# A change to a kernel

A Trainium2 kernel in raw Bass. Each change is traced through the code before it is run; then its result is given, and at the end why.

## The inputs

The reference program's inputs, by name, type and shape:

~~~text
x: float32 [2, 1024, 256]
ctx_1024: float32 [2, 154, 256]
fside_Bx16xSxS2_0: float32 [2, 16, 1024, 154]
mask_Bx16xSxS2_bk1: bool [2, 16, 1024, 154]
L0_attn_W_to: float32 [128, 256]
L0_attn_log_decay: float32 [64]
L0_attn_frequencies: float32 [64]
L0_attn_W_from: float32 [256, 128]
L0_attn_ln1_g: float32 [256]
L0_attn_ln1_b: float32 [256]
L0_attn_ln3_g: float32 [256]
L0_attn_ln3_b: float32 [256]
L0_attn_W_ffn1: float32 [1024, 256]
L0_attn_b_ffn1: float32 [1024]
L0_attn_W_ffn2: float32 [256, 1024]
L0_attn_b_ffn2: float32 [256]
L0_xattn_Wq: float32 [256, 256]
L0_xattn_bq: float32 [256]
L0_xattn_Wk: float32 [256, 256]
L0_xattn_bk: float32 [256]
L0_xattn_Wv: float32 [256, 256]
L0_xattn_bv: float32 [256]
L0_xattn_Wo: float32 [256, 256]
L0_xattn_bo: float32 [256]
L0_ffn_w1: float32 [1024, 256]
L0_ffn_conv_w: float32 [1024, 1, 3]
L0_ffn_conv_b: float32 [1024]
L0_ffn_w2: float32 [256, 1024]
L1_attn_Q: float32 [64, 256, 16]
L1_attn_K: float32 [64, 256, 16]
L1_attn_V: float32 [64, 256, 16]
L1_attn_W: float32 [256, 64, 16]
L1_xattn_q_weights: float32 [256, 16, 64]
L1_xattn_k_weights: float32 [256, 16, 64]
L1_xattn_v_weights: float32 [256, 16, 64]
L1_xattn_g_weights: float32 [256, 16, 64]
L1_xattn_g_bias: float32 [16, 64]
L1_xattn_o_weights: float32 [16, 64, 256]
L1_xattn_o_bias: float32 [256]
L1_ffn_w_gate: float32 [768, 256]
L1_ffn_w_up: float32 [768, 256]
L1_ffn_w_down: float32 [256, 768]
~~~

## The kernel

This version passes the check below. Parts that the changes do not touch are left out, as marked.

~~~python
from contextlib import ExitStack
import numpy as np
import concourse.bass as bass
from concourse import mybir
F32 = mybir.dt.float32
F32R = mybir.dt.float32r
BF16 = mybir.dt.bfloat16
U8 = mybir.dt.uint8
ALU = mybir.AluOpType
ACT = mybir.ActivationFunctionType
AX = mybir.AxisListType
P = 128
B, S, D = 2, 1024, 256
N = B * S
NT = N // P
BT = S // P
DC = D // P
S2 = 154
H = 16
# ... lines 20 to 22 left out
ENGINES = ("pe", "act", "dve", "pool", "sp")
CREDIT = 256
class Token:
    def __init__(self, stage, eng, idx, lag=0):
        self.stage, self.eng, self.idx, self.lag = stage, eng, idx, lag
    def back(self, lag=1):
        return Token(self.stage, self.eng, self.idx, lag)
# ... lines 30 to 35 stand in the diff
        self.queue = {e: [] for e in ENGINES}
        self.signals = dict.fromkeys(ENGINES, 0)
        prog.stages.append(self)
        self.debug = {}
    def step(self, eng, fn, *waits, mark=None):
        self.queue[eng].append((waits, fn, None, mark))
        self.signals[eng] += 1
        return Token(self, eng, self.signals[eng])
    def join(self):
        for e in ENGINES:
            self.queue[e].append((dict(self.signals), None, None, "join"))
    def group(self, name):
        return Group(self.prog.sem(name), self)
    def dma(self, eng, group, fn, *waits):
        group.count += 1
        self.queue[eng].append((waits, fn, group, None))
    def pe(self, fn, *w):
        return self.step("pe", fn, *w)
    def act(self, fn, *w):
        return self.step("act", fn, *w)
    def dve(self, fn, *w, mark=None):
# ... lines 57 to 62 stand in the diff
        self.progress = {e: self.sem("progress_" + e) for e in ENGINES}
        self.alone = {e: self.sem("alone_" + e) for e in ENGINES}
    def sem(self, name):
        self.names += 1
        return self.ctx.enter_context(self.nc.semaphore(f"{name}_{self.names}"))
    def emit(self):
        base = dict.fromkeys(ENGINES, CREDIT)
        for s in self.stages:
# ... lines 71 to 73 left out
            s.end = dict(base)
# ... lines 75 to 78 left out
    def run(self, name, eng):
        eng.sem_inc(self.progress[name], CREDIT)
        before = None
        for s in self.stages:
            if before is not None:
                for other in ENGINES:
                    if before.end[other] > CREDIT:
                        eng.wait_ge(self.progress[other], before.end[other])
# ... lines 87 to 94 left out
    def body(self, name, eng, s, i):
        waited = {}
        held = False
        if s.n > 1 and s.fence:
            for other in ENGINES:
                if s.signals[other]:
                    eng.wait_ge(self.progress[other], s.base[other] + i * s.signals[other])
                    if name == "sp":
                        eng.sem_inc(self.alone[name], 1)
            eng.sem_inc(self.alone[name], 1)
        for waits, fn, group, mark in s.queue[name]:
            if mark == "join":
                for other in ENGINES:
                    if waits[other]:
                        eng.wait_ge(self.progress[other], s.base[other] + i * s.signals[other] + waits[other])
                        if name == "sp" and s.n > 1:
                            eng.sem_inc(self.alone[name], 1)
                if s.n > 1:
                    eng.sem_inc(self.alone[name], 1)
# ... lines 114 to 119 stand in the diff
                    value = 16 * w.count * ((i + 1) if here else w.stage.n)
                    if waited.get(id(w)):
                        continue
                    waited[id(w)] = True
                    held = held or here
                    eng.wait_ge(w.sem, value)
                    continue
                here = w.stage is s
                key = (w.eng, w.lag, here)
                at = w.idx if here else w.stage.base[w.eng] + (w.stage.n - 1) * w.stage.signals[w.eng] + w.idx
                if waited.get(key, -1) >= at:
                    continue
                waited[key] = at
                if here:
                    assert w.lag <= 0 or s.base[w.eng] > s.signals[w.eng] * w.lag
                    at = s.base[w.eng] + (i - w.lag) * s.signals[w.eng] + w.idx
                    held = True
                eng.wait_ge(self.progress[w.eng], at)
                if name == "sp" and here and s.n > 1:
                    eng.sem_inc(self.alone[name], 1)
            if held and s.n > 1 and (name in ("pool", "sp") or mark == "alone"):
                eng.sem_inc(self.alone[name], 1)
            held = False
            last = fn(eng, i)
            s.debug[name] = last
            if group is None:
                last.then_inc(self.progress[name], 1)
            else:
                last.then_inc(group.sem, 16)
def build(nc, a, out):
    ctx = ExitStack()
    with ctx:
        ctx.enter_context(nc.allow_non_contiguous_dma(reason="small vectors, read as columns"))
        pr = Program(nc, ctx)
# ... lines 154 to 157 left out
        def cols(t, start, n):
            return t[:, bass.ds(start, n)]
        PS = ctx.enter_context(nc.psum_tensor("PS", [P, 8, 512], F32))
        X = sb("X", [P, NT * D])
        XT = sb("XT", [P, DC, N])
        ident = sb("ident", [P, P])
# ... lines 164 to 167 left out
        xs = sb("xs", [P, D])
        st6 = sb("st6", [P, 6])
        mv = sb("mv", [P, 2])
        rstd = sb("rstd", [P, 2])
# ... lines 172 to 182 left out
        def flip(st, src, dst, waits=(), banks=(6, 7), split=4):
# ... lines 184 to 186 left out
            last = None
            for n, k in enumerate(range(0, len(src), split)):
# ... lines 189 to 192 left out
                def tr(e, i, part=part, ps=ps, width=width):
                    for q, x in enumerate(part):
                        m = e.transpose(ps[0:width, q * P:q * P + x.shape[0]], x, idn[0:x.shape[0], 0:x.shape[0]])
                    return m
                t = st.pe(tr, *waits, read.get(bank))
                d = dst[n]
                cp = (lambda e, i, d=d, ps=ps, m=len(part), w=width: e.copy(d, ps[0:w, 0:m * P])) if n % 2 else \
                     (lambda e, i, d=d, ps=ps, m=len(part), w=width: e.tensor_copy(d, ps[0:w, 0:m * P]))
                read[bank] = st.act(cp, t) if n % 2 else st.dve(cp, t)
                last = (last or []) + [read[bank]]
            return last
        def stats(st, src, t):
            t = st.dve(lambda e, i: e.bn_stats(st6[:, :], src), t)
# ... lines 206 to 223 stand in the diff
            W2T = sb("W2T", [P, 8, D], scope=sc)
            wtT = sb("wtT", [P, DC, P], scope=sc)
            wfT = sb("wfT", [P, D], scope=sc)
            vr = sb("vr", [P, S], scope=sc)
            vi = sb("vi", [P, S], scope=sc)
# ... lines 229 to 272 left out
            def affine_flip(st, t, tile, g, dst):
                t = stats(st, r[:, :], t)
                t = st.dve(lambda e, i: e.tensor_scalar(xs[:, :], r[:, :], mv[:, 0:1], rstd[:, 1:2], ALU.subtract, ALU.mult), t)
                def tr(e, i):
                    for c in range(DC):
                        m = e.transpose(PS[:, 7, c * P:(c + 1) * P], xs[:, c * P:(c + 1) * P], ident[:, :])
                    return m
# ... lines 280 to 301 left out
            C = 64
            W = 6 * (C + 1)
# ... lines 304 to 307 left out
            first = sq[:, 0, :].rearrange("p (t k) -> p t k", k=6)
            second = sq[:, 1, :].rearrange("p (t k) -> p t k", k=6)
# ... lines 310 to 338 left out
            free, made = [None] * 3, []
            for k in range(8):
                def mm(e, i, k=k):
                    for c in range(DC):
                        m = e.matmul(PS[:, k % 3, :], W1T[:, c, k * P:(k + 1) * P], XT[:, c, bass.ds(i * 512, 512)], start=c == 0, stop=c == DC - 1)
                    return m
                t = st.pe(mm, free[k % 3])
                free[k % 3] = st.act(lambda e, i, k=k: e.activation(hT[:, k, :], PS[:, k % 3, :], ACT.Gelu, bias=b1c[:, k:k + 1]), t)
            made = free[7 % 3]
            t = None
            for q in range(4):
                def mm(e, i, q=q):
                    for k in range(8):
                        m = e.matmul(PS[:, 4, 0:D], hT[:, k, q * P:(q + 1) * P], W2T[:, k, :], start=k == 0, stop=k == 7)
                    return m
                t = st.pe(mm, made, t)
# ... lines 355 to 361 stand in the diff
            cm = sb("cm", [P, B, D], scope=lo)
            ct = sb("ct", [P, B, D], scope=lo)
            st = Stage(pr, "context")
            g = st.group("load_context")
            st.dma("sp", g, lambda e, i: e.dma_start(cm[:, :, :], a["ctx_1024"][:, 0:P, :].rearrange("b k d -> k b d")))
            st.dma("sp", g, lambda e, i: e.dma_start(ct[0:KT, :, :], a["ctx_1024"][:, P:S2, :].rearrange("b k d -> k b d")))
            flip(st, [cm[:, b, c * P:(c + 1) * P] for b in range(B) for c in range(DC)],
                 [ctxT[:, :, b * S2:b * S2 + P] for b in range(B)], (g,), banks=(6, 7), split=2)
            def tails(e, i):
                for b in range(B):
                    for c in range(DC):
                        m = e.transpose(PS[:, 5, (b * DC + c) * 32:(b * DC + c) * 32 + KT], ct[0:KT, b, c * P:(c + 1) * P], ident[0:KT, 0:KT])
# ... lines 374 to 378 left out
        def cross(name, dv, WQ, WK, WV, WO, load, qcol, kcol, vrow, orow, gate=None, bias=None, mask=None, qscale=1.0):
            hp = P // dv
            M = H // hp
            with ExitStack() as sc:
                kT = sb(name + "kT", [P, S2], scope=sc)
                Kbd = sb(name + "Kbd", [P, M, hp * S2], scope=sc)
                Vm = sb(name + "Vm", [P, H, P], scope=sc)
                nvt = 4 if dv == 16 else 8
                Vt = sb(name + "Vt", [P, nvt, P], scope=sc)
                hm = sb(name + "hm", [P, hp], scope=sc)
                qT = sb(name + "qT", [P, M, P], scope=sc)
                sS = sb(name + "S", [P, H, S2], scope=sc)
                nm = sb(name + "nm", [P, H], scope=sc)
                sm = sb(name + "sm", [P, H], scope=sc)
                rl = sb(name + "rl", [P, H], scope=sc)
                Pm = sb(name + "Pm", [P, H, P], scope=sc)
                Pt = sb(name + "Pt", [P, H, 32], scope=sc)
                PT = sb(name + "PT", [P, 20, P], scope=sc)
                yT = sb(name + "yT", [P, M, P], scope=sc)
                if gate:
                    gT = sb(name + "gT", [P, M, P], scope=sc)
                if bias is not None:
                    bs = sb(name + "bs", [P, H, S2], scope=sc)
                    mk = sb(name + "mk", [P, H, S2], U8, scope=sc)
# ... lines 403 to 405 left out
                def batch(b):
# ... lines 407 to 410 left out
                    for m in range(M):
                        def mm(e, i, m=m, b=b):
# ... lines 413 to 423 left out
                    for k in range(0, E, 512):
# ... lines 425 to 435 left out
                        h0 = k // dv
                        for j in range(hp):
                            n = nh // hp
                            dst = Vm[:, h0 + j:h0 + nh:hp, j * dv:(j + 1) * dv]
                            src = PS[:, bank, 0:w].rearrange("p (m j v) -> p m j v", j=hp, v=dv)[:, :, j, :]
                            if vrow is None:
                                st.dve(lambda e, i, dst=dst, src=src: e.tensor_copy(dst, src), t, zv)
                            else:
                                vb = vrow[:, 0:w].rearrange("p (m j v) -> p m j v", j=hp, v=dv)[:, :, j, :]
                                st.dve(lambda e, i, dst=dst, src=src, vb=vb: e.tensor_tensor(dst, src, vb, ALU.add), t, zv)
                        for h in range(h0, h0 + nh):
                            blk = h // 4 if dv == 16 else h // hp
                            j = h % 4
                            dst = Vt[32 * j:32 * j + KT, blk, (h % hp) * dv:(h % hp + 1) * dv]
                            src = PS[0:KT, bank + 1, (h - h0) * dv:(h - h0 + 1) * dv]
                            if vrow is None:
                                st.act(lambda e, i, dst=dst, src=src: e.copy(dst, src), t, zt)
# ... lines 453 to 562 stand in the diff
            wT = {k: sb("x0" + k + "T", [P, DC, D], scope=sc) for k in ("Wq", "Wk", "Wv", "Wo")}
            raw = {k: sb("x0" + k, [P, DC, D], scope=sc) for k in ("Wq", "Wk", "Wv", "Wo")}
            colv = sb("x0col", [P, 6], scope=sc)
            bvr = sb("x0bv", [P, D], scope=sc)
            bor = sb("x0bo", [P, D], scope=sc)
            st = Stage(pr, "cross attention 0 weights")
            g = st.group("load_cross0")
            for k in raw:
                st.dma("sp", g, lambda e, i, k=k: e.dma_start(raw[k][:, :, :], a["L0_xattn_" + k].rearrange("(c p) d -> p c d", p=P)))
            st.dma("act", g, lambda e, i: e.dma_start(bvr[:, :], rows(a["L0_xattn_bv"])))
            st.dma("act", g, lambda e, i: e.dma_start(bor[:, :], rows(a["L0_xattn_bo"])))
            st.dma("act", g, lambda e, i: e.dma_start(colv[:, 0:2], a["L0_xattn_bq"].rearrange("(c p) -> p c", p=P)))
# ... lines 575 to 641 left out
                def tr(e, i):
                    for c in range(DC):
                        m = e.transpose(PS[:, 6, 0:P].bitcast(BF16)[:, c * P:(c + 1) * P], xi[:, c * P:(c + 1) * P], identb[:, :])
                    return m
# ... lines 646 to 676 left out
                def tile(q, t, tprev):
                    qs = slice(q * P, (q + 1) * P)
                    def tr(e, i, qs=qs):
                        for k in range(EC):
                            m = e.transpose(PS[:, k // 4, (k % 4) * P:(k % 4 + 1) * P], hs[:, k, qs], ident[:, :])
                        return m
                    t = st.pe(tr, t, tprev)
                    t = st.dve(lambda e, i: e.tensor_reduce(am[:, :], PS[:, 0:2, :], AX.XY, ALU.max, apply_absolute_value=True), t)
                    ts, td = row_scale(st, t, s5[:, q, :], am[:, :], wsc[:, 3:4], 0, None)
                    t = spread(st, ts, s5[:, q, 2:3], 5)
                    t = st.act(lambda e, i: e.copy(rsb[:, :], PS[:, 5, 0:P]), t)
                    t = st.dve(lambda e, i, qs=qs: e.tensor_tensor(hm_[:, :, :], hs[:, :, qs], bass.AP(rsb, 0, [[P, P], [0, EC], [1, P]]), ALU.mult), t)
                    t = st.dve(lambda e, i: e.tensor_scalar(hq[:, :, :], hm_[:, :, :], MAGIC, MAGIC, ALU.add, ALU.subtract), t)
                    def mm(e, i):
                        for k in range(EC):
                            m = e.matmul(PS[:, 4, 0:D], hq[:, k, :], w2i[:, k, :], start=k == 0, stop=k == EC - 1)
                        return m
                    t = st.pe(mm, t)
                    T = lambda i, b=b, q=q: i * 4 + q + b * BT
                    t = st.dve(lambda e, i, q=q, T=T: e.scalar_tensor_tensor(r[:, :], PS[:, 4, 0:D], s5[:, q, 3:4], cols(X, T(i) * D, D), ALU.mult, ALU.add), t)
                    return norm(st, t, T)
# ... lines 698 to 703 left out
        HP = H // 2
        def causal_attention(sc):
            YT = sb("YT", [P, HP, S], scope=sc)
# ... lines 707 to 719 left out
            with ExitStack() as inner:
# ... lines 721 to 733 left out
                        def tr(e, i):
                            for q in range(8):
                                m = e.transpose(PS[:, bank, q * 64:(q + 1) * 64], v[:, hf * 8 + q, c * P:(c + 1) * P], ident[0:64, 0:64])
                            return m
# ... lines 738 to 788 left out
                    def project(k, blk):
                        bank = bank_()
                        sl = slice(blk * 512, (blk + 1) * 512)
                        def mm(e, i):
                            for c in range(DC):
                                m = e.matmul(PS[:, bank, :], wp[:, k, c, :], XT[:, c, b * S + blk * 512:b * S + (blk + 1) * 512], start=c == 0, stop=c == DC - 1)
                            return m
                        t = carry["projected"] = st.pe(mm, tw[k], free[bank])
                        if k == 2:
                            free[bank] = done["v", blk] = st.act(lambda e, i: e.copy(vT[:, sl], PS[:, bank, :]), t, carry.get("turned"))
                            return
                        for h in range(2):
                            src = PS[h * 64:h * 64 + 64, bank, :]
                            if k == 0:
                                for half in range(2):
                                    th = st.act(lambda e, i, h=h, half=half, src=src: e.copy(u["qhi"][half * 64:half * 64 + 64, h, sl], src), t, read)
                                free[bank] = done["q", blk] = st.dve(lambda e, i, h=h, src=src: e.tensor_tensor(
                                    u["q2"][0:64, h, sl], src, u["qhi"][h * 64:h * 64 + 64, h, sl].bitcast(F32), ALU.subtract), th, read)
                            else:
                                th = st.act(lambda e, i, h=h, src=src: e.copy(u["khl"][0:64, h, sl], src), t, read)
                                th = st.act(lambda e, i, h=h, src=src: e.copy(u["k2"][0:64, h, sl], src), t, read)
                                free[bank] = done["k", blk] = st.dve(lambda e, i, h=h, src=src: e.tensor_tensor(
                                    u["khl"][64:P, h, sl], src, u["khl"][0:64, h, sl].bitcast(F32), ALU.subtract), th, read)
                    def values_(hf):
                        bank = bank_()
                        def tr(e, i):
                            for q in range(4):
                                m = e.transpose(PS[:, bank, q * P:(q + 1) * P], vT[:, (hf * 4 + q) * P:(hf * 4 + q + 1) * P], ident[:, :])
                            return m
# ... lines 818 to 845 left out
                def attend(st, b, pair, u, carry):
# ... lines 847 to 852 left out
                    def scores(qb, j, n):
                        c0 = max(0, (j - 4 * qb) * P)
                        q0, q1 = qb * 512 + c0, (qb + 1) * 512
                        for h in range(2):
                            adder = (st.pool, st.dve)[h]
                            bank, slot = 2 * (n % 2) + h, 2 * (n % 3) + h
                            o = slice(c0, 512)
                            def mm(e, i, h=h, bank=bank):
                                diag = j >= 4 * qb
                                e.matmul(PS[:, bank, o], u["khl"][:, h, j * P:(j + 1) * P], u["qhi"][:, h, q0:q1], start=True, stop=False, skip_group_check=True)
                                m = e.matmul(PS[:, bank, o], u["k2"][:, h, j * P:(j + 1) * P], u["q2"][:, h, q0:q1], start=False, stop=not diag, skip_group_check=True)
                                if diag:
                                    m = e.matmul(PS[:, bank, c0:c0 + P], identb[:, :], mkq[:, :], start=False, stop=True, skip_group_check=True)
                                return m
                            t = st.pe(mm, free[bank], *ready)
                            t = free[bank] = held[h] = st.act(lambda e, i, bank=bank, slot=slot: e.activation(px[:, slot, o], PS[:, bank, o], ACT.Exp, scale=1.0 / 256), t, *used[slot])
                            dst, src = sp_[:, qb, h, o], px[:, slot, o]
                            used[slot] = []
                        return [held[0], held[1]]
# ... lines 872 to 887 left out
                    def values(qb, j, n, ts, first):
                        c0 = max(0, (j - 4 * qb) * P)
                        def mm(e, i):
                            for h in range(2):
                                m = e.matmul(PS[h * 64:(h + 1) * 64, 4, c0:512], u["V"][:, j, h * 64:(h + 1) * 64], px[:, 2 * (n % 3) + h, c0:512],
                                             start=j == 0, stop=j == 4 * qb + 3, skip_group_check=True)
                            return m
                        t = st.pe(mm, *ts, first)
                        for h in range(2):
                            used[2 * (n % 3) + h].append(t)
                        return t
                    state = {"n": carry.get("n", 0), "y": carry.get("y")}
                    waiting = []
                    def turn(qb, j):
                        ts = scores(qb, j, state["n"])
                        if waiting:
                            add(*waiting[-1])
                        waiting.append((qb, j, state["n"], ts))
                        if len(waiting) > 2:
                            values(*waiting.pop(0), state["y"])
                        state["n"] += 1
                    def close(qb):
                        add(*waiting[-1])
                        while waiting:
                            ty = values(*waiting.pop(0), state["y"])
                        def mm(e, i):
# ... lines 914 to 917 left out
                        dst = lambda i: YT[:, bass.ds(pair(i), 1), qb * 512:(qb + 1) * 512].rearrange("p o q -> p (o q)")
# ... lines 919 to 921 left out
                        pieces = []
                        def invert(c):
                            pieces.append(st.dve(lambda e, i: e.reciprocal(rc[:, c * P:(c + 1) * P], PS[:, 5, c * P:(c + 1) * P]), t, carry.get("rc") if c == 0 else None))
                        def finish():
                            invert(3)
                            carry["l"] = pieces[-1]
                            carry["rc"] = st.pool(lambda e, i: e.tensor_tensor(dst(i), dst(i), rc[:, :], ALU.mult), pieces[-1], y)
                        y = state["y"]
                        carry["later"] += [lambda c=c: invert(c) for c in range(3)] + [finish]
                        carry["read" + u["name"]] = ty
                        carry["n"] = state["n"]
                    out_ = []
                    for qb in range(2):
# ... lines 935 to 965 stand in the diff
        with ExitStack() as sc:
            causal_attention(sc)
        def cross_attention_1(sc):
            w = {k: sb("x1" + k, [P, DC, H * 64], scope=sc) for k in "qkvg"}
            wo = sb("x1o", [P, HP, D], scope=sc)
            gcol = sb("x1gb", [P, HP], scope=sc)
            bor = sb("x1bo", [P, D], scope=sc)
            st = Stage(pr, "cross attention 1 weights")
            g = st.group("load_cross1")
            for k in w:
                st.dma("sp", g, lambda e, i, k=k: e.dma_start(w[k][:, :, :], a[f"L1_xattn_{k}_weights"].rearrange("(c p) h e -> p c (h e)", p=P)))
            st.dma("sp", g, lambda e, i: e.dma_start(wo[:, :, :], a["L1_xattn_o_weights"].rearrange("(m j) v o -> (j v) m o", j=2)))
# ... lines 978 to 980 left out
            cross("x1", 64, lambda c, m: w["q"][:, c, m * P:(m + 1) * P], lambda c, m: w["k"][:, c, m * P:(m + 1) * P],
                  lambda c, k, n: w["v"][:, c, k:k + n], lambda m: wo[:, m, :], None, None, None, None, bor,
                  gate=(lambda c, m: w["g"][:, c, m * P:(m + 1) * P], gcol),
                  bias=a["fside_Bx16xSxS2_0"], mask=a["mask_Bx16xSxS2_bk1"], qscale=0.125)
        with ExitStack() as sc:
            cross_attention_1(sc)
        IC = 6
        QMAX = 32767.0
        def swiglu_network(sc):
            wT = {k: sb(f"f{k}T", [P, DC, IC * P], scope=sc) for k in ("gate", "up")}
# ... lines 991 to 1044 left out
            free = [None] * 4
            n = 0
            for s, k, dst in ((0, "up", U), (1, "gate", G)):
                for m in range(IC):
                    bank = n % 4
                    def mm(e, i, k=k, m=m, bank=bank):
# ... lines 1051 to 1057 left out
                tm = st.dve(lambda e, i, s=s: e.tensor_reduce(mx[:, 12 + s:13 + s], mx[:, s * IC:(s + 1) * IC], AX.X, ALU.max), free[bank])
# ... lines 1059 to 1077 left out
            st = Stage(pr, "product", N // 512)
# ... lines 1079 to 1081 left out
            st = Stage(pr, "step of product")
            step_of(4, None, st)
            oq = sb("oq", [P, IC, P], scope=sc)
            st = Stage(pr, "down and last norm", NT)
            t = quantise(st, 4, lambda i: G[:, :, bass.ds(i * P, P)], lambda i: oq[:, :, :], None)
            def mm(e, i):
                for m in range(IC):
                    x = e.matmul(PS[:, 0, 0:D], oq[:, m, :], wdT[:, m, :], start=m == 0, stop=m == IC - 1)
# ... lines 1090 to 1096 stand in the diff
        with ExitStack() as sc:
            swiglu_network(sc)
        pr.emit()
_INS = ["x", "ctx_1024", "fside_Bx16xSxS2_0", "mask_Bx16xSxS2_bk1", "L0_attn_W_to", "L0_attn_log_decay",
        "L0_attn_frequencies", "L0_attn_W_from", "L0_attn_ln1_g", "L0_attn_ln1_b", "L0_attn_ln3_g", "L0_attn_ln3_b",
        "L0_attn_W_ffn1", "L0_attn_b_ffn1", "L0_attn_W_ffn2", "L0_attn_b_ffn2", "L0_xattn_Wq", "L0_xattn_bq",
# ... lines 1103 to 1126 left out
~~~

## The check

Each version is built for the chip and then run in the instruction-level simulator with its race detector on. The run must end, and the outputs must be finite and agree with the reference within bounds. A version can fail by a data race, a semaphore race, a deadlock, NaN or inf, wrong values, a read of memory that it has not written, or a refusal by the build. The simulator fills memory that was never written with NaN and refuses most reads of bytes that still belong to an earlier tile. The race detector takes semaphore waits and drains, with what follows from them, as order. Queue order serves between TensorE's matmuls and transposes, except in the row-tile case below; on another engine it does not order a compute instruction's write after an earlier compute instruction's read, whatever the distance. It also counts as data races, when nothing orders them, two engines on one PSUM bank and 32-partition quadrant, reads included; two matmuls from different row tiles of one tiling mode into one bank and quadrant; and two Pool instructions in which different Q7 cores both read or both write the same 16 partitions, the cores being counted from each operand's start partition. A wait on an engine's compute instruction covers its earlier compute instructions. Most reads of SBUF or PSUM bytes last written under another tensor's name are refused, padding included.

## Change 1, to the kernel above

~~~diff
--- before.py
+++ after.py
@@ -30,6 +30,9 @@
 class Group:
     def __init__(self, sem, stage):
         self.sem, self.stage, self.count = sem, stage, 0
+class Arrival:
+    def __init__(self, group, count):
+        self.sem, self.count = group.sem, count
 class Stage:
     def __init__(self, prog, name, n=1, fence=True):
         self.prog, self.name, self.n, self.fence = prog, name, n, fence
@@ -57,6 +60,18 @@
         return self.step("dve", fn, *w, mark=mark)
     def pool(self, fn, *w):
         return self.step("pool", fn, *w)
+def weave(first, second, spare=0, later=()):
+    n, m = len(first), len(second)
+    i = k = 0
+    while i < n or k < m:
+        if k >= m or (i < n and i * m <= k * (n - spare)):
+            first[i]()
+            i += 1
+        else:
+            second[k]()
+            k += 1
+        if later:
+            later.pop(0)()
 class Program:
     def __init__(self, nc, ctx):
         self.nc, self.ctx, self.stages, self.names = nc, ctx, [], 0
@@ -114,6 +129,10 @@
                 continue
             for w in waits:
                 if w is None:
+                    continue
+                if isinstance(w, Arrival):
+                    eng.wait_ge(w.sem, 16 * w.count(i))
+                    held = held or s.n > 1
                     continue
                 if isinstance(w, Group):
                     here = w.stage is s
@@ -206,18 +225,25 @@
             t = st.dve(lambda e, i: e.bn_aggr(mv[:, :], st6[:, :]), t, mark="alone")
             t = st.pool(lambda e, i: e.tensor_scalar(rstd[:, 0:1], mv[:, 1:2], 1e-5, None, ALU.add), t)
             return st.pool(lambda e, i: e.tensor_tensor(rstd[:, 1:2], rstd[:, 0:1], neghalf[:, :], ALU.pow), t)
-        def norm(st, t, tile, keep=True, after=None):
-            t = stats(st, r[:, :], t)
-            t = st.dve(lambda e, i: e.tensor_scalar(xs[:, :], r[:, :], mv[:, 0:1], rstd[:, 1:2], ALU.subtract, ALU.mult), t)
-            if not keep:
-                return t
-            st.pool(lambda e, i: e.tensor_copy(cols(X, tile(i) * D, D), xs[:, :]), t)
-            def tr(e, i):
-                for c in range(DC):
-                    m = e.transpose(PS[:, 7, c * P:(c + 1) * P], xs[:, c * P:(c + 1) * P], ident[:, :])
-                return m
-            t = st.pe(tr, t)
-            return st.act(lambda e, i: e.copy(XT[:, :, bass.ds(tile(i) * P, P)], PS[:, 7, 0:D].rearrange("p (c q) -> p c q", c=DC)), t)
+        def norm_steps(st, t, tile):
+            held = {}
+            def scale():
+                s = stats(st, r[:, :], t() if callable(t) else t)
+                held["t"] = s = st.dve(lambda e, i: e.tensor_scalar(xs[:, :], r[:, :], mv[:, 0:1], rstd[:, 1:2], ALU.subtract, ALU.mult), s)
+                st.pool(lambda e, i: e.tensor_copy(cols(X, tile(i) * D, D), xs[:, :]), s)
+            def turn():
+                def tr(e, i):
+                    for c in range(DC):
+                        m = e.transpose(PS[:, 7, c * P:(c + 1) * P], xs[:, c * P:(c + 1) * P], ident[:, :])
+                    return m
+                s = st.pe(tr, held["t"])
+                held["end"] = st.act(lambda e, i: e.copy(XT[:, :, bass.ds(tile(i) * P, P)], PS[:, 7, 0:D].rearrange("p (c q) -> p c q", c=DC)), s)
+            return scale, turn, held
+        def norm(st, t, tile):
+            scale, turn, held = norm_steps(st, t, tile)
+            scale()
+            turn()
+            return held["end"]
         sc = ExitStack()
         with sc:
             W1T = sb("W1T", [P, DC, 4 * D], scope=sc)
@@ -355,7 +381,6 @@
                 tx = st.pool(lambda e, i, q=q: e.tensor_tensor(cols(X, (i * 4 + q) * D, D), cols(X, (i * 4 + q) * D, D), b2s[:, :], ALU.add), t)
                 t = st.dve(lambda e, i, q=q: e.scalar_tensor_tensor(r[:, :], PS[:, 4, 0:D], 0.1, cols(X, (i * 4 + q) * D, D), ALU.mult, ALU.add), t, tx)
                 t = norm(st, t, lambda i, q=q: i * 4 + q)
-        NC = 1 + 0
         KT = S2 - P
         ctxT = sb("ctxT", [P, DC, B * S2])
         with ExitStack() as lo:
@@ -453,110 +478,140 @@
                             else:
                                 vb = vrow[0:KT, h * dv:(h + 1) * dv]
                                 st.dve(lambda e, i, dst=dst, src=src, vb=vb: e.tensor_tensor(dst, src, vb, ALU.add), t, zt)
-                    st = Stage(pr, name + " attention", BT)
-                    T = lambda i, b=b: i + b * BT
-                    if bias is not None:
-                        g1 = st.group(name + "_bias")
-                        st.dma("sp", g1, lambda e, i, b=b: e.dma_start(bs[:, :, :], bias[b, :, bass.ds(i * P, P), :].rearrange("h q k -> q h k")))
-                        g2 = st.group(name + "_mask")
-                        st.dma("sp", g2, lambda e, i, b=b: e.dma_start(mk[:, :, :], mask[b, :, bass.ds(i * P, P), :].rearrange("h q k -> q h k")))
-                    def proj(W, dst, half, evac, free):
-                        bank = (0, 6)[half]
-                        ms = list(range(half * 4, min(M, half * 4 + 4)))
+                    arrived = {}
+                    def fetch(st, tile, group, *waits):
+                        st.dma("sp", group, lambda e, i: e.dma_start(bs[:, :, :], bias[b, :, bass.ds(tile(i) * P, P), :].rearrange("h q k -> q h k")), *waits)
+                        st.dma("sp", group, lambda e, i: e.dma_start(mk[:, :, :], mask[b, :, bass.ds(tile(i) * P, P), :].rearrange("h q k -> q h k")), *waits)
+                    halves = range((M + 3) // 4)
+                    def project(st, tile, W, dst, hf, bank, evac, *waits):
+                        ms = list(range(hf * 4, min(M, hf * 4 + 4)))
                         def mm(e, i):
                             for q, m in enumerate(ms):
                                 for c in range(DC):
-                                    x = e.matmul(PS[:, bank, q * P:(q + 1) * P], W(c, m), XT[:, c, bass.ds(T(i) * P, P)], start=c == 0, stop=c == DC - 1)
+                                    x = e.matmul(PS[:, bank, q * P:(q + 1) * P], W(c, m), XT[:, c, bass.ds((tile(i) + b * BT) * P, P)], start=c == 0, stop=c == DC - 1)
                             return x
-                        t = st.pe(mm, free)
+                        t = st.pe(mm, *waits)
                         for q, m in enumerate(ms):
                             r_ = st.act(lambda e, i, q=q, m=m: evac(e, dst[:, m, :], PS[:, bank, q * P:(q + 1) * P], m), t)
                         return r_
-                    halves = range((M + 3) // 4)
-                    if qcol is None:
-                        ev = lambda e, d, s, m: e.mul(d, s, qscale)
+                    def probabilities(st, tile, carry, ready=None, after=None):
+                        tq, free, last = {}, [None] * 3, {}
+                        if qcol is None:
+                            ev = lambda e, d, s, m: e.mul(d, s, qscale)
+                        else:
+                            ev = lambda e, d, s, m: e.activation(d, s, ACT.Identity, scale=qscale, bias=qcol[:, m:m + 1])
+                        def queries(hf):
+                            tq[hf] = project(st, tile, WQ, qT, hf, 0, ev, tq.get(hf - 1))
+                        pieces = [(m, j, min(3, hp - j)) for m in range(M) for j in range(0, hp, 3)]
+                        def scores(n, m, j, w):
+                            bank = 1 + n % 3
+                            h0 = m * hp + j
+                            src = PS[:, bank, 0:w * S2]
+                            own = sS[:, h0:h0 + w, :]
+                            t = st.pe(lambda e, i: e.matmul(src, qT[:, m, :], Kbd[:, m, j * S2:(j + w) * S2], start=True, stop=True), tq[m // 4], free[n % 3])
+                            if bias is not None:
+                                bb = bs[:, h0:h0 + w, :].rearrange("p h k -> p (h k)")
+                                t = free[n % 3] = last["bias"] = st.dve(lambda e, i: e.tensor_tensor(own.rearrange("p h k -> p (h k)"), src, bb, ALU.add), t, ready)
+                                src3 = own
+                            else:
+                                src3 = src.rearrange("p (h k) -> p h k", h=w)
+                            t = st.dve(lambda e, i: e.tensor_reduce(nm[:, h0:h0 + w], src3, AX.X, ALU.max, negate=True), t)
+                            for h in range(w):
+                                te = st.act(lambda e, i, h=h: e.activation(sS[:, h0 + h, :], src3[:, h, :], ACT.Exp, bias=nm[:, h0 + h:h0 + h + 1], accum_out=sm[:, h0 + h:h0 + h + 1]), t)
+                            if bias is None:
+                                free[n % 3] = te
+                            last["exp"] = te
+                        def normalise(h0):
+                            h1 = h0 + 8
+                            t = last["exp"]
+                            tr_ = st.dve(lambda e, i: e.reciprocal(rl[:, h0:h1], sm[:, h0:h1]), t)
+                            if mask is not None:
+                                t = last["mask"] = st.dve(lambda e, i: e.tensor_tensor(sS[:, h0:h1, :], sS[:, h0:h1, :], mk[:, h0:h1, :], ALU.mult), t, ready)
+                            rb = lambda w: bass.AP(rl, h0, [[H, P], [1, 8], [0, w]])
+                            st.pool(lambda e, i: e.tensor_tensor(Pm[:, h0:h1, :], sS[:, h0:h1, 0:P], rb(P), ALU.mult), t, tr_, carry.get("flipped"))
+                            st.pool(lambda e, i: e.tensor_tensor(Pt[:, h0:h1, 0:KT], sS[:, h0:h1, P:S2], rb(KT), ALU.mult), t, tr_, carry.get("flipped"))
+                        steps = []
+                        for n, (m, j, w) in enumerate(pieces):
+                            if j == 0 and m % 4 == 0:
+                                steps.append(lambda m=m: queries(m // 4))
+                            steps.append(lambda n=n, m=m, j=j, w=w: scores(n, m, j, w))
+                            if m * hp + j + w in (8, H):
+                                steps.append(lambda h0=m * hp + j + w - 8: normalise(h0))
+                        if after:
+                            steps.append(lambda: after(last["bias"], last["mask"]))
+                        return steps
+                    def result(st, tile, carry):
+                        free, pts, tg, ty, left = {}, [], {}, [], {}
+                        def gates(hf):
+                            WG, gcol = gate
+                            tg[hf] = project(st, tile, WG, gT, hf, 6, lambda e, d, s, m: e.activation(d, s, ACT.Sigmoid, bias=gcol[:, m:m + 1]), tg.get(hf - 1))
+                        def turn(n):
+                            bank = 4 + n % 2
+                            srcs = [Pm[:, 4 * n + q, :] if n < 4 else Pt[:, 4 * q:4 * q + 4, :].rearrange("p h k -> p (h k)") for q in range(4)]
+                            def tr(e, i):
+                                for q, x in enumerate(srcs):
+                                    y = e.transpose(PS[:, bank, q * P:(q + 1) * P], x, ident[:, :])
+                                return y
+                            t = carry["flipped"] = st.pe(tr, free.get(bank))
+                            dst = PT[:, 4 * n:4 * n + 4, :].rearrange("p n q -> p (n q)")
+                            if n % 2:
+                                free[bank] = st.act(lambda e, i: e.copy(dst, PS[:, bank, :]), t)
+                            else:
+                                free[bank] = st.dve(lambda e, i: e.tensor_copy(dst, PS[:, bank, :]), t)
+                            pts.append(free[bank])
+                        def values(hf):
+                            bank = 4 + hf
+                            def pv(e, i):
+                                for q, m in enumerate(range(hf * 4, min(M, hf * 4 + 4))):
+                                    o = PS[:, bank, q * P:(q + 1) * P]
+                                    for j in range(hp):
+                                        e.matmul(o, Vm[:, m * hp + j, :], PT[:, m * hp + j, :], start=j == 0, stop=False)
+                                    if dv == 16:
+                                        for t4 in (2 * m, 2 * m + 1):
+                                            x = e.matmul(o, Vt[:, t4, :], PT[:, 16 + t4, :], start=False, stop=t4 == 2 * m + 1)
+                                    else:
+                                        x = e.matmul(o, Vt[:, m, :], PT[:, 16 + m // 2, :], start=False, stop=True)
+                                return x
+                            t = st.pe(pv, *pts)
+                            ms = slice(hf * 4, min(M, hf * 4 + 4))
+                            w = (ms.stop - ms.start) * P
+                            dst = yT[:, ms, :].rearrange("p m q -> p (m q)")
+                            if gate:
+                                ty.append(st.dve(lambda e, i: e.tensor_tensor(dst, PS[:, bank, 0:w], gT[:, ms, :].rearrange("p m q -> p (m q)"), ALU.mult), t, tg[hf]))
+                            else:
+                                ty.append(st.dve(lambda e, i: e.tensor_copy(dst, PS[:, bank, 0:w]), t))
+                        def out_():
+                            T = lambda i: tile(i) + b * BT
+                            tx = st.pool(lambda e, i: e.tensor_tensor(cols(X, T(i) * D, D), cols(X, T(i) * D, D), orow[:, :], ALU.add))
+                            def oproj(e, i):
+                                for m in range(M):
+                                    x = e.matmul(PS[:, 7, D:2 * D], yT[:, m, :], WO(m), start=m == 0, stop=m == M - 1)
+                                return x
+                            t = st.pe(oproj, *ty)
+                            left["t"] = st.dve(lambda e, i: e.tensor_tensor(r[:, :], PS[:, 7, D:2 * D], cols(X, T(i) * D, D), ALU.add), t, tx)
+                        scale, flipx, _ = norm_steps(st, lambda: left["t"], lambda i: tile(i) + b * BT)
+                        nothing = lambda: None
+                        return ([lambda hf=hf: gates(hf) for hf in halves] if gate else []) + \
+                            [lambda n=n: turn(n) for n in range(5)] + [lambda hf=hf: values(hf) for hf in halves] + \
+                            [out_, scale, nothing, nothing, flipx]
+                    st = Stage(pr, name + " first tile")
+                    if bias is not None:
+                        gb = st.group(name + "_bias_and_mask")
+                        fetch(st, lambda i: 0, gb)
+                        more = lambda st, tile: lambda *t: fetch(st, tile, gb, *t)
+                        at = lambda count: Arrival(gb, count)
                     else:
-                        ev = lambda e, d, s, m: e.activation(d, s, ACT.Identity, scale=qscale, bias=qcol[:, m:m + 1])
-                    tq = [proj(WQ, qT, hf, ev, None) for hf in halves]
-                    if gate:
-                        WG, gcol = gate
-                        tg = [proj(WG, gT, hf, lambda e, d, s, m: e.activation(d, s, ACT.Sigmoid, bias=gcol[:, m:m + 1]), tq[hf]) for hf in halves]
-                    else:
-                        tg = tq
-                    free = [None] * 3
-                    n = 0
-                    pieces = []
-                    for m in range(M):
-                        j = 0
-                        while j < hp:
-                            pieces.append((m, j, min(3, hp - j)))
-                            j += 3
-                    for n, (m, j, w) in enumerate(pieces):
-                        t = st.pe(lambda e, i, m=m, j=j, w=w, n=n: e.matmul(PS[:, 1 + n % 3, 0:w * S2], qT[:, m, :], Kbd[:, m, j * S2:(j + w) * S2], start=True, stop=True), tq[m // 4], free[n % 3])
-                        dst = sS[:, m * hp + j:m * hp + j + w, :].rearrange("p h k -> p (h k)")
-                        if bias is None:
-                            if n % 2:
-                                free[n % 3] = st.act(lambda e, i, dst=dst, n=n, w=w: e.copy(dst, PS[:, 1 + n % 3, 0:w * S2]), t)
-                            else:
-                                free[n % 3] = st.dve(lambda e, i, dst=dst, n=n, w=w: e.tensor_copy(dst, PS[:, 1 + n % 3, 0:w * S2]), t)
-                        else:
-                            bb = bs[:, m * hp + j:m * hp + j + w, :].rearrange("p h k -> p (h k)")
-                            free[n % 3] = st.dve(lambda e, i, dst=dst, n=n, w=w, bb=bb: e.tensor_tensor(dst, PS[:, 1 + n % 3, 0:w * S2], bb, ALU.add), t, g1)
-                    t = st.dve(lambda e, i: e.tensor_reduce(nm[:, :], sS[:, :, :], AX.X, ALU.max, negate=True), *free)
-                    for h in range(H):
-                        t = st.act(lambda e, i, h=h: e.activation(sS[:, h, :], sS[:, h, :], ACT.Exp, bias=nm[:, h:h + 1], accum_out=sm[:, h:h + 1]), t)
-                    tr_ = st.dve(lambda e, i: e.reciprocal(rl[:, :], sm[:, :]), t)
-                    rb = lambda w: bass.AP(rl, 0, [[H, P], [1, H], [0, w]])
-                    if mask is not None:
-                        t = st.dve(lambda e, i: e.tensor_tensor(sS[:, :, :], sS[:, :, :], mk[:, :, :], ALU.mult), t, g2)
-                    tm = st.pool(lambda e, i: e.tensor_tensor(Pm[:, :, :], sS[:, :, 0:P], rb(P), ALU.mult), t, tr_)
-                    tt = st.pool(lambda e, i: e.tensor_tensor(Pt[:, :, 0:KT], sS[:, :, P:S2], rb(KT), ALU.mult), t, tr_)
-                    free = {4: None, 5: None}
-                    pts = []
-                    for n in range(5):
-                        bank = 4 + n % 2
-                        srcs = [Pm[:, 4 * n + q, :] if n < 4 else Pt[:, 4 * q:4 * q + 4, :].rearrange("p h k -> p (h k)") for q in range(4)]
-                        def tr(e, i, srcs=srcs, bank=bank):
-                            for q, x in enumerate(srcs):
-                                y = e.transpose(PS[:, bank, q * P:(q + 1) * P], x, ident[:, :])
-                            return y
-                        t = st.pe(tr, tm if n < 4 else tt, free[bank])
-                        dst = PT[:, 4 * n:4 * n + 4, :].rearrange("p n q -> p (n q)")
-                        if n % 2:
-                            free[bank] = st.act(lambda e, i, dst=dst, bank=bank: e.copy(dst, PS[:, bank, :]), t)
-                        else:
-                            free[bank] = st.dve(lambda e, i, dst=dst, bank=bank: e.tensor_copy(dst, PS[:, bank, :]), t)
-                        pts.append(free[bank])
-                    ty = []
-                    for hf in halves:
-                        bank = (0, 6)[hf]
-                        def pv(e, i, hf=hf, bank=bank):
-                            for q, m in enumerate(range(hf * 4, min(M, hf * 4 + 4))):
-                                o = PS[:, bank, q * P:(q + 1) * P]
-                                for j in range(hp):
-                                    e.matmul(o, Vm[:, m * hp + j, :], PT[:, m * hp + j, :], start=j == 0, stop=False)
-                                if dv == 16:
-                                    for t4 in (2 * m, 2 * m + 1):
-                                        x = e.matmul(o, Vt[:, t4, :], PT[:, 16 + t4, :], start=False, stop=t4 == 2 * m + 1)
-                                else:
-                                    x = e.matmul(o, Vt[:, m, :], PT[:, 16 + m // 2, :], start=False, stop=True)
-                            return x
-                        t = st.pe(pv, tg[hf], *pts)
-                        ms = slice(hf * 4, min(M, hf * 4 + 4))
-                        w = (ms.stop - ms.start) * P
-                        dst = yT[:, ms, :].rearrange("p m q -> p (m q)")
-                        if gate:
-                            ty.append(st.dve(lambda e, i, dst=dst, bank=bank, w=w, ms=ms: e.tensor_tensor(dst, PS[:, bank, 0:w], gT[:, ms, :].rearrange("p m q -> p (m q)"), ALU.mult), t))
-                        else:
-                            ty.append(st.dve(lambda e, i, dst=dst, bank=bank, w=w: e.tensor_copy(dst, PS[:, bank, 0:w]), t))
-                    def oproj(e, i):
-                        for m in range(M):
-                            x = e.matmul(PS[:, 7, D:2 * D], yT[:, m, :], WO(m), start=m == 0, stop=m == M - 1)
-                        return x
-                    t = st.pe(oproj, *ty)
-                    tx = st.pool(lambda e, i: e.tensor_tensor(cols(X, T(i) * D, D), cols(X, T(i) * D, D), orow[:, :], ALU.add))
-                    t = st.dve(lambda e, i: e.tensor_tensor(r[:, :], PS[:, 7, D:2 * D], cols(X, T(i) * D, D), ALU.add), t, tx)
-                    norm(st, t, T)
+                        more = lambda st, tile: None
+                        at = lambda count: None
+                    weave(probabilities(st, lambda i: 0, {}, at(lambda i: 2), more(st, lambda i: 1)), [])
+                    st = Stage(pr, name + " attention", BT - 2)
+                    carry = {}
+                    weave(result(st, lambda i: i, carry), probabilities(st, lambda i: i + 1, carry, at(lambda i: 2 * i + 4), more(st, lambda i: i + 2)))
+                    st = Stage(pr, name + " last tiles")
+                    carry = {}
+                    weave(result(st, lambda i: BT - 2, carry), probabilities(st, lambda i: BT - 1, carry, at(lambda i: 2 * BT)))
+                    st = Stage(pr, name + " last tile")
+                    weave(result(st, lambda i: BT - 1, {}), [])
                 for b in range(B):
                     batch(b)
         def cross_attention_0(sc):
@@ -935,31 +990,19 @@
                         out_ += [lambda qb=qb, j=j: turn(qb, j) for j in range(4 * qb + 4)]
                         out_.append(lambda qb=qb: close(qb))
                     return out_
-                def both(a_, b_, later):
-                    n, m = len(a_), len(b_)
-                    ia = ib = 0
-                    while ia < n or ib < m:
-                        if ib >= m or (ia < n and ia * m <= ib * (n - 3)):
-                            a_[ia]()
-                            ia += 1
-                        else:
-                            b_[ib]()
-                            ib += 1
-                        if later:
-                            later.pop(0)()
                 st = Stage(pr, "causal first pair")
-                both(prepare(st, 0, lambda i: 0, sets[0], {"later": []}), [], [])
+                weave(prepare(st, 0, lambda i: 0, sets[0], {"later": []}), [])
                 for b in range(B):
                     st = Stage(pr, "causal attention", HP // 2 - 1)
                     carry = {"later": []}
                     for s in range(2):
-                        both(attend(st, b, lambda i, s=s: 2 * i + s, sets[s], carry), prepare(st, b, lambda i, s=s: 2 * i + s + 1, sets[1 - s], carry), carry["later"])
+                        weave(attend(st, b, lambda i, s=s: 2 * i + s, sets[s], carry), prepare(st, b, lambda i, s=s: 2 * i + s + 1, sets[1 - s], carry), spare=3, later=carry["later"])
                     while carry["later"]:
                         carry["later"].pop(0)()
                     st = Stage(pr, "causal last pairs")
                     carry = {"later": []}
-                    both(attend(st, b, lambda i: HP - 2, sets[0], carry), prepare(st, b, lambda i: HP - 1, sets[1], carry), carry["later"])
-                    both(attend(st, b, lambda i: HP - 1, sets[1], carry), prepare(st, b + 1, lambda i: 0, sets[0], carry) if b + 1 < B else [], carry["later"])
+                    weave(attend(st, b, lambda i: HP - 2, sets[0], carry), prepare(st, b, lambda i: HP - 1, sets[1], carry), spare=3, later=carry["later"])
+                    weave(attend(st, b, lambda i: HP - 1, sets[1], carry), prepare(st, b + 1, lambda i: 0, sets[0], carry) if b + 1 < B else [], spare=3, later=carry["later"])
                     while carry["later"]:
                         carry["later"].pop(0)()
                     output(b)
@@ -1090,7 +1133,8 @@
                 return x
             t = st.pe(mm, t)
             t = st.dve(lambda e, i: e.tensor_tensor(r[:, :], PS[:, 0, 0:D], cols(X, i * D, D), ALU.add), t)
-            t = norm(st, t, lambda i: i, keep=False)
+            t = stats(st, r[:, :], t)
+            t = st.dve(lambda e, i: e.tensor_scalar(xs[:, :], r[:, :], mv[:, 0:1], rstd[:, 1:2], ALU.subtract, ALU.mult), t)
             g = st.group("store")
             st.dma("sp", g, lambda e, i: e.dma_start(out.rearrange("b s d -> (b s) d")[bass.ds(i * P, P), :], xs[:, :]), t)
             st.step("sp", lambda e, i: e.nop(), g)
~~~

### Trace

1. Hunks in order.
   - `Arrival` is added: a semaphore and a count that is a function of `i`.
   - `weave` is added; it generalises the removed `both`, with `spare` and `later`.
   - `body` gains a wait on `w.sem` for `16 * w.count(i)`.
   - `norm` is split into `norm_steps` (`scale`, `turn`). It touches `r`, `xs`, `st6`, `mv`, `rstd`, `X`, `XT` and bank 7.
   - `NC` is removed.
   - The `cross` attention is software-pipelined. `result` of tile i is woven with `probabilities` of tile i+1 over stages of 1, 6, 1 and 1 trips. It touches `bs`, `mk`, `qT`, `sS`, `nm`, `sm`, `rl`, `Pm`, `Pt`, `PT`, `gT`, `yT`, banks 0 to 7 and one DMA semaphore per batch.
   - The causal stages call `weave` with `spare=3`.
   - The last norm is written inline.

2. Can two DMA trips blur the `Arrival` count? Each `fetch` issues two DMAs, so 32 per tile.
   - First stage: tile 0 brings 32 and the wait is 16*2 = 32. Tile 1 is fetched only after `last["bias"], last["mask"]`, both of which follow that wait.
   - Attention stage: trip 0 waits for 64, trip 5 for 16*14 = 224, and trip i fetches tile i+2, which is 2 to 7.
   - Last tiles: the wait is 256, which is all 16 DMAs.
   - At each wait every DMA issued so far is needed. The Trainium skill's DMA page warns that a shared semaphore may be filled by a later DMA; here the later one is issued only after the earlier wait has passed. Closed by `after(last["bias"], last["mask"])`.

3. Are `bs` and `mk` overwritten too early? `last["bias"]` is the eighth bias add and `last["mask"]` the second mask multiply, both on DVE. A wait on an instruction covers the earlier ones, so all readers precede the DMA.

4. Does `norm_steps` keep its order? `t() if callable(t) else t` leaves a `Token` or `None` alone, and `left["t"]` exists because `out_` precedes `scale`. The transposes into bank 7 wait on `held["t"]`, a DVE instruction later than the read of `PS[:, 7, D:2 * D]`. The copy into `XT` waits on those transposes, which follow the gate matmuls that read the same columns. Closed.

5. PSUM banks in the woven stage: queries use 0, scores 1 to 3, turns 4 and 5, values 4 and 5, gates 6, output and flip 7.
   - Values wait for `*pts`, all five evacuations of banks 4 and 5.
   - Scores wait on `free[n % 3]`. Without bias this is the last exp on ACT, which itself waited for the DVE maximum, so both readers are covered.
   - The second half of queries or gates waits on the ACT token of the first half.
   - Across trips the fence `s.base[other] + i * s.signals[other]` makes every engine wait for all of them. No conflict.

6. `sS`, `nm`, `sm`, `rl` within one trip: bias add (DVE), maximum (DVE, waits), exp (ACT, waits), reciprocal and mask (DVE, wait on the last exp), Pool multiply (waits on both). Heads 0 to 7 and 8 to 15 are disjoint. Closed by `t, tr_` on the Pool steps.

7. `Pm` and `Pt` have one copy each. In a trip, `turn` must read tile i's copy before `normalise` overwrites it with tile i+1's. The only wait of `normalise` that names a turn is `carry.get("flipped")`, read when the step is built, so it names only turns already emitted. Are all five turns emitted before `normalise(0)`? That depends on `weave`, whose test is `i * m <= k * n` with `spare=0`.

8. Cross 0, taken with head width 16 (D/H = 256/16) and no gate, as its call is left out: `hp` = 8, M = 2, one half. The first list has 5 + 1 + 5 = 11 entries. The second is queries, s0, s1, s2, norm0, s3, s4, s5, norm8, which is 9. Run of 9i <= 11k:
   - turn0, queries, turn1 (9<=11), s0, turn2 (18<=22), s1, turn3 (27<=33), s2, turn4 (36<=44), then 45<=44 fails and norm0 runs.
   - All five turns come first, and `flipped` names turn4. That stage is safe.

9. Cross 1, `cross("x1", 64, ...)`: `hp` = 2, M = 8, two halves, gate present. The first list is gates0, gates1, turn0 to turn4, values0, values1, out, scale, two empty, flipx: n = 14. The second is q0, s0, s1, s2, s3, norm0, q1, s4 to s7, norm8, fetch: m = 13. Run of 13i <= 14k:
   - gates0 (0<=0), q0; gates1 (13<=14), s0; turn0 (26<=28), s1; turn1 (39<=42), s2; turn2 (52<=56), s3; turn3 (65<=70).
   - Now i = 6, k = 5: 78 <= 70 is false, so norm0 is built. `carry["flipped"]` is turn3.
   - Next k = 6: 78 <= 84, so turn4 is built after norm0.

10. What do these two touch? norm0 on Pool writes `Pt[:, h0:h1, 0:KT]`, heads 0 to 7, columns 0 to 25. turn4 (n = 4) takes `Pt[:, 4 * q:4 * q + 4, :]` for q = 0 to 3, that is heads 0 to 15. Groups q = 0 and q = 1 overlap the Pool write.

11. Does any wait order them?
    - turn4 waits on `free.get(bank)`, bank 4, the DVE evacuation of turn2. That token is older than the mask multiply and reciprocal that norm0 needs, and it names no Pool instruction.
    - norm0 waits on the DVE mask, the reciprocal and turn3 on PE; turn4 is later on PE than turn3.
    - Other PE waits before turn4 in the trip are on exp-free tokens: `tq`, `tg`, and the bias adds in `free`. None follows norm0.
    - So neither side waits for the other: the PE read and the Pool write of the same `Pt` bytes are unordered. The values are not safe either: tile i's transposed tail may be tile i+1's.

12. Remaining weaves. "last tiles" of cross 1 has m = 12: at i = 6, k = 5, 72 <= 70 is false, so turn4 again follows norm0. `Pm` is safe for norm0, because heads 0 to 7 are read by turns 0 and 1. norm8 is emitted later, after turn4. The causal calls pass `spare=3`, which restores the `n - 3` of `both`, and the first call has no later list, as before. The inlined last norm keeps both of its DVE steps.

13. Weighing: the DMA counts, banks and fences close, and cross 0 is ordered. Cross 1 builds and runs, but on its first woven trip Pool's write of `Pt` heads 0 to 7 and PE's turn4 read have no order in any schedule. The race detector should report that conflict. Wrong values would be the consequence, ranked second because the race is met at the access itself. The forecast is a data race in the woven attention of cross 1.

Verdict before the run: it fails with a data race (chance of passing: 4 in 100).

### Result

The version failed with a data race.

~~~text
RaceCondition: Single-core race (core 0)
WRITE(x1Pt) without proper synchronization with prior op READ(x1Pt) which is PE instruction #4732, but this WRITE is only synchronized with PE instructions through #4731.
Prior Instruction I-4039 :  PE Matmult wait:S[progress_dve_3]>=R[PE_tmp_4036] out=[dt.float32@PS_set+2048:[[4096, 128], [1, 128]]] in=[dt.float32@ident_set:[[128, 128], [1, 128]], dt.float32@x1Pt_set:[[512, 128], [1, 128]]] start_tensor_calc=True stop_tensor_calc=True is_transpose=True tile_size=(128, 128) tile_position=(0, 0) 
Current Instruction I-15163 :  PL TensorTensor out=[dt.float32@x1Pt_set:[[512, 128], [32, 8], [1, 26]]] in=[dt.float32@x1S_set+128:[[2464, 128], [154, 8], [1, 26]], dt.float32@x1rl_set:[[16, 128], [1, 8], [0, 26]]] op=AluOpType.mult  update:S[progress_pool_4]++1
~~~

## Trying a fix

Steps 9 to 12 found this fault. The read, I-4039, is turn4's transpose of `x1Pt` into bank 4 (`PS_set+2048`); the write, I-15163, is norm0's `Pt` multiply over 8 heads, 26 columns. PE #4731 ends turn3, and #4732 begins turn4. Repair: build turn4 first, since only it reads `Pt`.

~~~diff
--- before.py
+++ after.py
@@ -593,5 +593,5 @@
                         nothing = lambda: None
                         return ([lambda hf=hf: gates(hf) for hf in halves] if gate else []) + \
-                            [lambda n=n: turn(n) for n in range(5)] + [lambda hf=hf: values(hf) for hf in halves] + \
+                            [lambda n=n: turn(n) for n in (4, 0, 1, 2, 3)] + [lambda hf=hf: values(hf) for hf in halves] + \
                             [out_, scale, nothing, nothing, flipx]
                     st = Stage(pr, name + " first tile")
~~~

norm0 now names turn2, and PE order puts turns 4, 0 and 1 at or before it: all readers of `Pt` and of `Pm` heads 0 to 7. turn3 reads only heads 12 to 15 and precedes norm8, also in the last tiles. Turns 4 and 0 share bank 4 in a row, but `free` orders them, and values still wait for all `pts`. No count or space changes. The remaining risk is a later fault that this race hid. Chance of passing: 88 in 100.

The patched version passed the check.

The pass confirms that the new turn order removes the race; the patched version was not run on a chip. It cures the fault: in cross attention 1, `turn(4)` is built before `normalise(0)`, with no wait added. It gives up the bank alternation between the first two turns, since `turn(0)` waits for the evacuation of bank 4 by `turn(4)`.

## Why change 1 failed

The deciding rule is the check's: between a PE read and a Pool write, only semaphore waits and drains, with what follows from them, give order. A wait on a PE instruction covers earlier PE work and nothing later.

The earlier kernel handled one tile per trip: turns waited on `tm` or `tt`, and the fence separated trips.

On a chip the hazard is real, since the Trainium skill's architecture overview says engines synchronise only by semaphores. PE probably often reads first; not run.

The trace in hindsight. The forecast before the first run was right, and steps 9 to 11 decided it; steps 9 and 10 hold, and so does step 11's conclusion. Step 11's list of PE waits leaves out those of `turn(2)` and `turn(3)` on the evacuations of `turn(0)` and `turn(1)`; these too come before `normalise(0)`. Step 12 speaks of two DVE steps in the last norm, where `stats` alone issues two; all of them are kept. Steps 1 and 12 say that the causal calls pass `spare=3`; the call for the first pair passes none, which changes nothing because its second list is empty. Step 8 rested on a guess, since the cross attention 0 call is left out. Step 12's "last tiles" finding has the same cause, and the patched version removes it too: there `turn(4)` comes at 12*2 <= 14*2, before `normalise(0)`. Step 11's suggestion of wrong tail values was not run.

To carry over. When two step lists are woven and a guard token is read from a shared dict as a step is built, run the weave for each list length and check that every reader of the bytes that the writer overwrites is covered by the token the writer takes, or is ordered with the writer in another way. A reader of other bytes of an SBUF buffer, such as `turn(3)` beside `normalise(0)`, may come later.
